# A change to a kernel

A Trainium2 kernel in raw Bass. Each change is traced through the code before it is run; then its result is given, and at the end why.

## The inputs

From the reference program:

~~~python
kernel_name = 'mk_gnn_ffn_d1_gnn_r64_a5ac6f'
~~~

The reference program's inputs, by name, type and shape:

~~~text
x: float32 [10000, 512]
src: int32 [2500]
dst: int32 [2500]
edge_attr_128: float32 [2500, 128]
L0_gnn_W1: float32 [512, 640]
L0_gnn_b1: float32 [512]
L0_gnn_W2: float32 [512, 512]
L0_gnn_b2: float32 [512]
L0_gnn_W_ih: float32 [1536, 512]
L0_gnn_W_hh: float32 [1536, 512]
L0_gnn_b_ih: float32 [1536]
L0_gnn_b_hh: float32 [1536]
L0_gnn_gamma: float32 [512]
L0_gnn_beta: float32 [512]
L0_gnn_run_mean: float32 [512]
L0_gnn_run_var: float32 [512]
L0_ffn_Wg: float32 [512, 8]
L0_ffn_bg: float32 [8]
L0_ffn_W1: float32 [8, 512, 32]
L0_ffn_b1: float32 [8, 32]
L0_ffn_W2: float32 [8, 32, 512]
L0_ffn_b2: float32 [8, 512]
L0_ffn_Ws1: float32 [512, 32]
L0_ffn_bs1: float32 [32]
L0_ffn_Ws2: float32 [32, 512]
L0_ffn_bs2: float32 [512]
~~~

## The kernel

This version passes the check below. Parts that the changes do not touch are left out, as marked.

~~~python
import concourse.bass as bass
from concourse import mybir
F32 = mybir.dt.float32
F32R = mybir.dt.float32r
I32 = mybir.dt.int32
U32 = mybir.dt.uint32
ALU = mybir.AluOpType
ACT = mybir.ActivationFunctionType
AX_X = mybir.AxisListType.X
P = 128
EPS = 1e-5
def gnn_ffn(nc, x, src, dst, dst_rows, attr_t, w1t, b1, w2t, b2, wih_t, whh_t, b_ih, b_hh, gamma, beta,
            run_mean, run_var, wg, bg, ew1, eb1, ew2, eb2, ws1, bs1, ws2, bs2, out):
    N, D = x.shape
    R, EC = src.shape
    NT = N // R
    E = R * EC
    DK = D // P
    K1 = w1t.shape[0] // P
    G3 = 3 * D
    NE = wg.shape[1]
    HE = ew1.shape[1]
    HS = ws1.shape[1]
    HF = HE // NE
    F1 = NE + HE + HS
    KF = 3
# ... lines 27 to 29 left out
    SW = SUP * R
# ... lines 31 to 45 left out
    f1_hi = place("f1_hi", [P, DK, F1], F32R)
    f1_lo = place("f1_lo", [P, DK, F1], F32R)
# ... lines 48 to 50 left out
    bn_shift = place("bn_shift", [R, D])
    hn_bias = place("hn_bias", [R, D])
    f1_bias = place("f1_bias", [R, F1])
# ... lines 54 to 60 left out
    bank = [nc.alloc_psum_tensor(f"bank{k}", [P, 512], F32) for k in range(8)]
    def sem(name):
        return nc.alloc_semaphore(name)
    def wait_from(eng, s, n):
        if not isinstance(n, int) or n > 0:
            eng.wait_ge(s, n)
# ... lines 67 to 184 left out
    FW = KF - 1
# ... lines 186 to 191 left out
    loads += [([
        (lambda s: s[:, 0:DK * F1].rearrange("p (k n) -> p k n", n=F1)[:, :, 0:NE], wgv),
        (lambda s: s[:, 0:DK * F1].rearrange("p (k n) -> p k n", n=F1)[:, :, NE:NE + HE], ew1v),
        (lambda s: s[:, 0:DK * F1].rearrange("p (k n) -> p k n", n=F1)[:, :, NE + HE:F1], ws1v)],
        DK * F1, f1_hi[:, :, :], f1_lo[:, :, :], F1)]
# ... lines 197 to 210 left out
    rows_of_biases = [
        (hn_bias[:, :], b_hh[2 * D:G3]),
        (f1_bias[:, 0:NE], bg), (f1_bias[:, NE:NE + HE], eb1), (f1_bias[:, NE + HE:F1], bs1),
# ... lines 214 to 216 left out
    with nc.Block() as block:
        @block.sync
        def _(sp):
# ... lines 220 to 266 left out
            for n, to in enumerate((bn_scale, bn_shift)):
# ... lines 268 to 276 left out
        def _(pool):
# ... lines 278 to 309 left out
            def add(g, first, last):
                ready = [pool.snap(g * SUP + j + 1) for j in range(first, last)]
                written = [pool.snap(16 * (g * SUP + j + 1)) for j in range(first, last)]
# ... lines 313 to 316 left out
                for j in range(first, last):
                    pool.wait_ge(sums_done, ready[j - first]).then_inc(held["pool"], 1)
                    pool.indirect_dma_start(out=agg, in_=sums[:, j, :], in_offset=None,
                                            out_offset=bass.IndirectOffsetOnAxis(ap=add_at[:, j:j + 1], axis=0),
                                            compute_op=ALU.add).then_inc(scattered, 16)
# ... lines 322 to 333 left out
            pool.tensor_tensor(bn_beta, bn_beta, bn_mean, ALU.subtract).then_inc(bn_step, 1)
# ... lines 335 to 339 left out
            add(0, 0, SUP - 1)
            with pool.Fori(1, NSUP - 2) as g:
# ... lines 342 to 344 left out
                add(g - 1, SUP - 1, SUP)
                add(g, 0, SUP - 1)
            front(NSUP - 1)
            for g in (NSUP - 2, NSUP - 1):
                add(g - 1, SUP - 1, SUP)
                add(g, 0, SUP - 1)
            add(NSUP - 1, SUP - 1, SUP)
        @block.scalar
        def _(act):
            def split_hi(n):
# ... lines 355 to 361 left out
                act.activation(hi, stage[:, n % 2, 0:width].rearrange("p (k n) -> p k n", n=cols), ACT.Copy)\
# ... lines 363 to 370 left out
            def attributes_hi(g1):
                wait_from(act, l1, DK * g1)
                act.wait_ge(attr_in, 16 * (g1 + 1))
                act.activation(m_hi_t[:, K1 - 1, :], attr[:, :], ACT.Copy).then_inc(t_hi, 1)
            def transposed_hi(g1, j):
                act.wait_ge(t_e, SUP * g1 + j + 1)
                act.activation(m_hi_t[:, 0:DK, j * R:(j + 1) * R],
                               bank[2 + j % 2][:, 0:DK * R].rearrange("p (k r) -> p k r", k=DK),
                               ACT.Copy).then_inc(t_hi, 1)
            def layer1(g, b):
# ... lines 381 to 387 left out
                act.activation(r_hi[:, b, :], r32[:, b % 2, :], ACT.Copy).then_inc(r_hi_done, 1)
            def take_sums(g, j):
                act.wait_ge(summed, SUP * g + j + 1)
                wait_from(act, scattered, 16 * (SUP * g + j - SUP + 1))
                act.activation(sums[:, j, :], bank[6 + j % 2][0:R, :], ACT.Copy).then_inc(sums_done, 1)
# ... lines 393 to 395 left out
            def supertile(g, first, last, splits):
# ... lines 397 to 400 left out
                if not last:
# ... lines 402 to 406 left out
                if not last:
# ... lines 408 to 410 left out
                for j in range(SUP):
                    act.wait_ge(msg_done, SUP * g + j + 1)
                    wait_from(act, summed, SUP * g + j - 1)
                    act.activation(msg_hi[:, j % 2, :], msg[:, :], ACT.Copy).then_inc(msg_hi_done, 1)
                    if j < 2 and not last:
# ... lines 416 to 435 left out
        def _(dve):
            def split_lo(n):
                dve.wait_ge(stage_hi, n + 1)
                _, width, hi, lo, cols = loads[n]
                if n == F2_LOAD:
                    dve.wait_ge(staged[n % 2], landed[n])
                    last = stage[:, n % 2, FW * D:KF * D]
                    dve.tensor_copy(f2_last_hi[:, :], last).then_inc(f2_step, 1)
                    dve.wait_ge(f2_step, 1)
                    dve.tensor_tensor(last, last, f2_last_hi[:, :].bitcast(F32), ALU.subtract).then_inc(f2_step, 1)
                    dve.wait_ge(f2_step, 2)
                    dve.tensor_scalar(last, last, is_lo[:, 0:1], None, ALU.mult).then_inc(f2_step, 1)
                    dve.wait_ge(f2_step, 3)
                    dve.scalar_tensor_tensor(f2_hi[:, FW, :], f2_last_hi[:, :].bitcast(F32), is_lo[:, 1:2], last,
                                             ALU.mult, ALU.add).then_inc(f2_step, 1)
                    dve.wait_ge(f2_step, 4)
                    width, hi = FW * D, f2_hi[:, 0:FW, :]
                dve.tensor_tensor(lo, stage[:, n % 2, 0:width].rearrange("p (k n) -> p k n", n=cols),
                                  hi.bitcast(F32), ALU.subtract).then_inc(stage_lo, 1)
# ... lines 455 to 457 left out
            def stats(g1):
# ... lines 459 to 468 left out
                dve.tensor_scalar(ve_e[:, :], mv_e[:, :, 1], EPS, None, ALU.add).then_inc(var_e, 1)
# ... lines 470 to 486 left out
            def slots():
# ... lines 488 to 491 left out
                dve.tensor_scalar(found_f[:, :], found_f[:, :], -1.0, float(E), ALU.mult, ALU.add).then_inc(top_step, 1)
# ... lines 493 to 503 left out
                dve.tensor_scalar(slot_f[:, :], first_place[:, 0:EC], -1.0, float(E), ALU.mult, ALU.add).then_inc(top_step, 1)
                dve.wait_ge(top_step, 10 + GE)
                dve.tensor_copy(slot_i[:, :], slot_f[:, :]).then_inc(top_step, 1)
                dve.tensor_scalar(slot_f[:, :], slot_f[:, :], trash[:, 0:1], None, ALU.subtract).then_inc(add_all_ready, 1)
# ... lines 508 to 511 left out
                dve.tensor_scalar(add_all[:, :], slot_f[:, :], trash[:, 0:1], None, ALU.add).then_inc(add_all_ready, 1)
            def attributes_lo(g1):
                wait_from(dve, l1, DK * g1)
                dve.wait_ge(t_hi, (SUP + 1) * g1 + 1)
                dve.tensor_tensor(m_lo_t[:, K1 - 1, :], attr[:, :], m_hi_t[:, K1 - 1, :].bitcast(F32), ALU.subtract)\
                    .then_inc(t_lo, 1)
            def transposed_lo(g1, j):
                dve.wait_ge(t_hi, (SUP + 1) * g1 + j + 2)
                dve.tensor_tensor(m_lo_t[:, 0:DK, j * R:(j + 1) * R],
                                  bank[2 + j % 2][:, 0:DK * R].rearrange("p (k r) -> p k r", k=DK),
                                  m_hi_t[:, 0:DK, j * R:(j + 1) * R].bitcast(F32), ALU.subtract).then_inc(t_lo, 1)
            def layer1(g, b):
# ... lines 524 to 526 left out
                dve.tensor_tensor(r_lo[:, b, :], r32[:, b % 2, :], r_hi[:, b, :].bitcast(F32), ALU.subtract)\
                    .then_inc(r_lo_done, 1)
            def supertile(g, first, last, splits):
# ... lines 530 to 539 left out
                if not last:
# ... lines 541 to 543 left out
                for j in range(SUP):
# ... lines 545 to 547 left out
                    dve.tensor_tensor(msg[:, :], bank[4 + j % 2][0:R, :], b2_row[:, :], ALU.add).then_inc(msg_done, 1)
# ... lines 549 to 554 left out
                    dve.tensor_tensor(msg_lo[:, :], msg[:, :], msg_hi[:, j % 2, :].bitcast(F32), ALU.subtract)\
                        .then_inc(msg_lo_done, 1)
                    if j < 2 and not last:
# ... lines 558 to 580 left out
            dve.tensor_scalar(is_lo[:, 1:2], is_lo[:, 0:1], -1.0, 1.0, ALU.mult, ALU.add).then_inc(is_lo_step, 1)
            dve.wait_ge(is_lo_step, 5)
            dve.wait_ge(bn_in, 64)
            dve.tensor_scalar(bn_cols[:, 3, :], bn_cols[:, 3, :], EPS, None, ALU.add).then_inc(bn_step, 1)
# ... lines 585 to 601 left out
        def _(pe):
            def transposes(g1, j):
                pe.wait_ge(h_e, SUP * g1 + j + 1)
                wait_from(pe, t_lo, (SUP + 1) * g1 + j if j >= 2 else (SUP + 1) * g1 + j - 1)
                for k in range(DK):
                    last = pe.transpose(bank[2 + j % 2][:, k * R:(k + 1) * R], hs[:, j, k * P:(k + 1) * P],
                                        ident[0:R, 0:R])
                last.then_inc(t_e, 1)
            def layer1(g, b):
# ... lines 611 to 614 left out
                for k in range(K1):
                    for w, m in ((w1_hi, m_hi_t), (w1_hi, m_lo_t), (w1_lo, m_hi_t)):
                        last = pe.matmul(bank[b % 2][:, 0:SW], w[:, k, b * P:(b + 1) * P], m[:, k, :],
                                         start=n == 0, stop=n == 3 * K1 - 1)
                        n += 1
                last.then_inc(l1, 1)
# ... lines 621 to 626 left out
            def layer2(g, j):
                wait_from(pe, msg_done, SUP * g + j - 1)
                n = 0
                for k in range(DK):
                    if j == 0:
                        pe.wait_ge(r_lo_done, DK * g + k + 1)
                    for r, w in ((r_hi, w2_hi), (r_hi, w2_lo), (r_lo, w2_hi)):
                        last = pe.matmul(bank[4 + j % 2][0:R, :], r[:, k, j * R:(j + 1) * R], w[:, k, :],
                                         start=n == 0, stop=n == 3 * DK - 1)
                        n += 1
                last.then_inc(l2, 1)
            def supertile(g, first, last):
# ... lines 639 to 642 left out
                if not last:
# ... lines 644 to 647 left out
                for j in range(SUP):
                    layer2(g, j)
                    if j < 2 and not last:
# ... lines 651 to 689 left out
    with nc.Block() as block:
# ... lines 691 to 736 left out
        def _(act):
            def hi(c, s):
                act.wait_ge(t_a, c + 1)
                wait_from(act, g_prod, 3 * (c - 1))
                act.activation(a_hi[:, s, :], bank[6 + s][:, 0:DK * R], ACT.Copy).then_inc(a_hi_done, 1)
            hi(0, 0)
            for k in range(2):
                act.wait_ge(staged2[k], 16)
                act.activation(whh_hi[:, k, :], stage2[:, k, :], ACT.Copy).then_inc(stage2_hi, 1)
            hi(1, 1)
            for k in range(2, 4):
                act.wait_ge(staged2[k % 2], 32)
                act.activation(whh_hi[:, k, :], stage2[:, k % 2, :], ACT.Copy).then_inc(stage2_hi, 1)
# ... lines 750 to 753 left out
        def _(dve):
            def lo(c, s):
                dve.wait_ge(a_hi_done, c + 1)
                dve.tensor_tensor(a_lo[:, s, :], bank[6 + s][:, 0:DK * R], a_hi[:, s, :].bitcast(F32), ALU.subtract)\
                    .then_inc(a_lo_done, 1)
            def add_bias(c, s, i):
                if not isinstance(i, int) or i > 0:
                    dve.wait_ge(g_stored[s], 16 * i)
                for q in range(3):
                    dve.wait_ge(g_prod, 3 * c + q + 1)
                    dve.tensor_tensor(g_out[:, s, q * D:(q + 1) * D], bank[3 * s + q][0:R, :],
                                      ig_bias[:, q * D:(q + 1) * D], ALU.add).then_inc(g_added, 1)
            def split(k):
                dve.wait_ge(stage2_hi, k + 1)
                dve.tensor_tensor(whh_lo[:, k, :], stage2[:, k % 2, :], whh_hi[:, k, :].bitcast(F32), ALU.subtract)\
# ... lines 769 to 771 left out
            dve.tensor_tensor(ig_bias[:, 0:2 * D], ig_bias[:, 0:2 * D], ig_bhh[:, :], ALU.add).then_inc(bias_done, 1)
# ... lines 773 to 789 left out
        def _(pe):
            def transposes(c, s, i):
                pe.wait_ge(agg_loaded[s], 16 * (i + 1))
                wait_from(pe, a_lo_done, c - 1)
                for k in range(DK):
                    last = pe.transpose(bank[6 + s][:, k * R:(k + 1) * R], agg_in[:, s, k * P:(k + 1) * P],
                                        ident[0:R, 0:R])
                last.then_inc(t_a, 1)
            def product(c, s):
                pe.wait_ge(a_lo_done, c + 1)
                for q in range(3):
                    wait_from(pe, g_added, 3 * (c - 2) + q + 1)
                    n = 0
                    for k in range(DK):
                        for a, w in ((a_hi, wih_hi), (a_hi, wih_lo), (a_lo, wih_hi)):
                            last = pe.matmul(bank[3 * s + q][0:R, :], a[:, s, k * R:(k + 1) * R],
                                             w[:, k, q * D:(q + 1) * D], start=n == 0, stop=n == 3 * DK - 1)
                            n += 1
                    last.then_inc(g_prod, 1)
# ... lines 809 to 825 left out
    x_h = place("x_h", [R, 2, D])
    x_h_b = place("x_h_b", [R, 2, D])
# ... lines 828 to 843 left out
    x1 = place("x1", [R, 2, D])
    h2 = place("h2", [R, 2, D])
    h2_hi = place("h2_hi", [P, DK * R], F32R)
    h2_lo = place("h2_lo", [P, DK * R], F32R)
    f1 = place("f1", [R, F1])
# ... lines 849 to 869 left out
    b_r, b_z, b_n, b_th, b_th2, b_thid, b_f1, b_f2 = bank
# ... lines 871 to 881 left out
    x_h_done = sem("x_h_done")
    x_h_b_done = sem("x_h_b_done")
# ... lines 884 to 888 left out
    z_prod = sem("z_prod")
# ... lines 890 to 893 left out
    z_pre_done = sem("z_pre_done")
# ... lines 895 to 902 left out
    x1_done = sem("x1_done")
    h2_done = sem("h2_done")
    h2_turned = sem("h2_turned")
    h2_hi_done = sem("h2_hi_done")
    h2_lo_done = sem("h2_lo_done")
    f1_prod = sem("f1_prod")
    f1_done = sem("f1_done")
# ... lines 910 to 920 left out
    hid_hi_done = sem("hid_hi_done")
    hid_lo_done = sem("hid_lo_done")
    f2_prod = sem("f2_prod")
    y_done = sem("y_done")
    y_stored = [sem("y_stored0"), sem("y_stored1")]
    x_tiles = x.rearrange("(p t) d -> p t d", t=NT)
    out_tiles = out.rearrange("(p t) d -> p t d", t=NT)
    FIRST = 4
    LOOPS = (NT - 2 - FIRST) // 2
    class Period:
        def __init__(self, i, j):
            self.i, self.j = i, j
            self.t = FIRST + 2 * i + j
        def has(self, k):
            return not isinstance(self.i, int) or 0 <= self.t + k < NT
        def slot(self, k):
            return (self.j + k) % 2
        def turn(self, k):
            return self.i + (FIRST + self.j + k - self.slot(k)) // 2
    def periods(eng, body):
        for j in range(-FIRST - 2, 0):
            body(Period(0, j))
        with eng.Fori(0, LOOPS) as i:
            for j in range(2):
                body(Period(i, j))
        for j in range(4):
            body(Period(LOOPS, j))
    with nc.Block() as block:
        @block.sync
        def _(sp):
            sp.dma_start(node_slot[:, :], slot_of_node.rearrange("(p t) o -> p (t o)", t=NT)).then_inc(table_in, 16)
            def body(p):
                t = p.t
                if not isinstance(p.i, int):
                    tile_x, tile_y = sp.snap(t + 2), sp.snap(t - 2)
                else:
                    tile_x, tile_y = t + 2, t - 2
                if p.has(2):
                    s = p.slot(2)
                    wait_from(sp, x_h_done, t + 1)
                    sp.dma_start(xt[:, s, :], x_tiles[:, bass.ds(tile_x, 1), :].rearrange("p o d -> p (o d)"))\
                        .then_inc(x_in[s], 16)
                if p.has(-2):
                    s = p.slot(-2)
                    sp.wait_ge(y_done, t - 1)
                    sp.dma_start(out_tiles[:, bass.ds(tile_y, 1), :].rearrange("p o d -> p (o d)"), y[:, s, :])\
                        .then_inc(y_stored[s], 16)
            periods(sp, body)
            for s in range(2):
                sp.wait_ge(y_stored[s], 16 * (NT // 2))
        @block.gpsimd
        def _(pool):
            for s in range(2):
                pool.memset(hid[:, s, HE + 3 * V:KF * P], 0.0).then_inc(hid_set, 1)
            pool.memset(extra[:, V - 1:V], 0.5).then_inc(hid_set, 1)
            pool.wait_ge(table_in, 16)
            def gather(p, k):
                s, t = p.slot(k), p.t
                pool.tensor_copy(slot_at[:, s:s + 1], node_slot[:, bass.ds(t + k, 1)]).then_inc(slot_copied, 1)
                pool.wait_ge(slot_copied, t + k + 1).then_inc(held["pool"], 1)
                pool.indirect_dma_start(out=gates[:, s, :], out_offset=None, in_=gates_in,
                                        in_offset=bass.IndirectOffsetOnAxis(ap=slot_at[:, s:s + 1], axis=0),
                                        ).then_inc(gates_loaded[s], 16)
            def norm(p, k, which):
                s = p.slot(k)
                pool.wait_ge(var_done[which], p.t + k + 1)
                pool.tensor_tensor(rstd[which][:, s:s + 1], var_eps[which][:, :], minus_half[0:R, 0:1], ALU.pow)\
                    .then_inc(rstd_done[which], 1)
                pool.wait_ge(rstd_done[which], p.t + k + 1)
                pool.tensor_tensor(shift[which][:, s:s + 1], neg_mean[which][:, :], rstd[which][:, s:s + 1], ALU.mult)\
                    .then_inc(shift_done[which], 1)
                if which == 1:
                    pool.tensor_tensor(one_rstd[:, s:s + 1], rstd[1][:, s:s + 1], ones_col[:, 0:1], ALU.add)\
                        .then_inc(shift_done[which], 1)
            def body(p):
                t = p.t
                if p.has(-1):
                    norm(p, -1, 2)
                if p.has(0):
                    s = p.slot(0)
# ... lines 1001 to 1011 stand in the diff
                    pool.wait_ge(hn_done, t + 1)
                    pool.tensor_tensor(r_hn[:, :], r_gate[:, :], hn[:, s, :], ALU.mult).then_inc(r_hn_done, 1)
                    wait_from(pool, n_done, t)
                    pool.wait_ge(gates_loaded[s], 16 * (p.turn(0) + 1))
                    pool.wait_ge(r_hn_done, t + 1)
                    pool.tensor_tensor(n_pre[:, :], r_hn[:, :], gates[:, s, 2 * D:G3], ALU.add).then_inc(n_pre_done, 1)
                if p.has(0):
                    s = p.slot(0)
                    pool.wait_ge(n_done, t + 1)
# ... lines 1021 to 1032 stand in the diff
            def body(p):
                t = p.t
                if p.has(1):
                    s = p.slot(1)
                    act.wait_ge(shift_done[1], 2 * (t + 2))
                    wait_from(act, h_n_done, t)
                    act.activation(h[:, s, :], xt[:, s, :], ACT.Identity, bias=shift[1][:, s:s + 1],
                                   scale=rstd[1][:, s:s + 1]).then_inc(h_done, 1)
                    wait_from(act, x_h_b_done, t)
                    act.activation(x_h[:, s, :], xt[:, s, :], ACT.Identity, bias=shift[1][:, s:s + 1],
                                   scale=one_rstd[:, s:s + 1]).then_inc(x_h_done, 1)
                if p.has(0):
                    s = p.slot(0)
                    act.wait_ge(n_prod, t + 1)
                    wait_from(act, hn_done, t - 1)
                    act.activation(hn_raw[:, s, :], b_n[0:R, :], ACT.Copy).then_inc(hn_raw_done, 1)
                if p.has(-1):
                    s = p.slot(-1)
                    act.wait_ge(shift_done[2], t)
                    wait_from(act, h2_turned, t - 2)
                    act.activation(h2[:, s, :], x1[:, s, :], ACT.Identity, bias=shift[2][:, s:s + 1],
                                   scale=rstd[2][:, s:s + 1]).then_inc(h2_done, 1)
                if p.has(-2):
                    act.wait_ge(gap_done, t - 1)
                    wait_from(act, comb2_done, t - 2)
                    act.activation(weight[:, 0:1], gap[:, :], ACT.Sigmoid).then_inc(weight_done, 1)
                    act.activation(weight[:, 1:2], gap[:, :], ACT.Sigmoid, scale=-1.0).then_inc(weight_done, 1)
                if p.has(1):
                    s = p.slot(1)
                    act.wait_ge(h_turned, t + 2)
                    wait_from(act, z_prod, t)
                    act.activation(h_hi[:, s, :], b_th[:, 0:DK * R], ACT.Copy).then_inc(h_hi_done, 1)
                if p.has(0):
# ... lines 1066 to 1079 stand in the diff
                    wait_from(act, h_new_done, t - 1)
                    act.activation(n_gate[:, s, :], n_pre[:, :], ACT.Tanh).then_inc(n_done, 1)
                    act.wait_ge(z_pre_done, t + 1)
                    wait_from(act, z_h_n_done, t)
                    act.activation(z_gate[:, :], z_pre[:, :], ACT.Sigmoid).then_inc(z_done, 1)
            periods(act, body)
        @block.vector
        def _(dve):
            dve.wait_ge(hid_set, 3)
            def norm_stats(p, k, which, rows_of):
                t = p.t
                dve.bn_stats(st[which][:, :], rows_of).then_inc(st_done[which], 1)
                dve.wait_ge(st_done[which], t + k + 1).then_inc(held["dve"], 1)
                dve.bn_aggr(mv[which][:, :], st[which][:, :]).then_inc(mv_done[which], 1)
                dve.wait_ge(mv_done[which], t + k + 1)
                wait_from(dve, shift_done[which], (3 - which) * (t + k))
                dve.tensor_scalar(neg_mean[which][:, :], mv[which][:, 0:1], -1.0, None, ALU.mult)
                dve.tensor_scalar(var_eps[which][:, :], mv[which][:, 1:2], EPS, None, ALU.add)\
                    .then_inc(var_done[which], 1)
            def body(p):
                t = p.t
                if p.has(0):
                    s = p.slot(0)
                    dve.wait_ge(r_prod, t + 1)
                    dve.wait_ge(gates_loaded[s], 16 * (p.turn(0) + 1))
                    wait_from(dve, r_done, t)
                    dve.tensor_tensor(r_pre[:, :], b_r[0:R, :], gates[:, s, 0:D], ALU.add).then_inc(r_pre_done, 1)
                if p.has(-2):
                    s = p.slot(-2)
                    dve.wait_ge(weight_done, 2 * (t - 1))
                    dve.wait_ge(comb1_done, 2 * t - 3)
                    dve.tensor_scalar(comb1[:, :], iota8[:, :], top_f[:, 0:1], weight[:, 0:1], ALU.is_equal, ALU.mult)\
                        .then_inc(comb1_done, 1)
                    dve.tensor_scalar(comb2[:, :], iota8[:, :], top_f[:, 1:2], weight[:, 1:2], ALU.is_equal, ALU.mult)\
                        .then_inc(comb2_done, 1)
                    dve.wait_ge(comb1_done, 2 * t - 2)
                    dve.wait_ge(comb2_done, t - 1)
                    wait_from(dve, hid_done, t - 2)
                    dve.tensor_tensor(extra[:, HS:HS + NE], comb1[:, :], comb2[:, :], ALU.add).then_inc(comb_done, 1)
                    dve.tensor_scalar(extra[:, 0:HS], f1[:, NE + HE:F1], 0.0, 0.5, ALU.max, ALU.mult)\
                        .then_inc(shared_done, 1)
                    dve.wait_ge(comb_done, t - 1)
                    wait_from(dve, hid_turned, t - 3)
                    dve.scalar_tensor_tensor(
                        hid[:, s, 0:HE].rearrange("p (e f) -> p e f", e=NE),
                        f1[:, NE:NE + HE].rearrange("p (e f) -> p e f", e=NE), 0.0,
                        extra[:, HS:HS + NE].unsqueeze(2).broadcast_to((R, NE, HF)), ALU.max, ALU.mult)
                    dve.wait_ge(shared_done, t - 1)
                    dve.tensor_copy(extra_hi[:, :], extra[:, :]).then_inc(extra_hi_done, 1)
                    dve.wait_ge(extra_hi_done, t - 1)
                    dve.tensor_copy(hid[:, s, HE:HE + 2 * V].rearrange("p (q v) -> p q v", q=2),
                                    extra_hi[:, :].bitcast(F32).unsqueeze(1).broadcast_to((R, 2, V)))
                    dve.tensor_tensor(hid[:, s, HE + 2 * V:HE + 3 * V], extra[:, :], extra_hi[:, :].bitcast(F32),
                                      ALU.subtract).then_inc(hid_done, 1)
                if p.has(1):
                    s = p.slot(1)
# ... lines 1136 to 1150 stand in the diff
                    wait_from(dve, z_done, t)
                    dve.tensor_tensor(z_pre[:, :], b_z[0:R, :], gates[:, s, D:2 * D], ALU.add).then_inc(z_pre_done, 1)
                if p.has(2):
# ... lines 1154 to 1164 stand in the diff
                    dve.wait_ge(h_n_done, t + 1)
                    dve.tensor_tensor(z_h_n[:, :], z_gate[:, :], h_n[:, :], ALU.mult).then_inc(z_h_n_done, 1)
                    dve.wait_ge(z_h_n_done, t + 1)
# ... lines 1168 to 1173 stand in the diff
                    dve.wait_ge(x1_done, t + 1)
                    norm_stats(p, 0, 2, x1[:, s, :])
                if p.has(-1):
                    s = p.slot(-1)
                    dve.wait_ge(f1_prod, t)
                    dve.tensor_tensor(f1[:, :], b_f1[0:R, 0:F1], f1_bias[:, :], ALU.add).then_inc(f1_done, 1)
                    dve.wait_ge(f1_done, t).then_inc(held["dve"], 1)
                    dve.max(top[:, :], f1[:, 0:NE]).then_inc(top_done, 1)
                    dve.wait_ge(top_done, t)
                    wait_from(dve, weight_done, 2 * (t - 1))
                    dve.tensor_tensor(gap[:, :], top[:, 0:1], top[:, 1:2], ALU.subtract).then_inc(gap_done, 1)
                    dve.max_index(top_i[:, :], top[:, :], f1[:, 0:NE]).then_inc(top_i_done, 1)
                    dve.wait_ge(top_i_done, t)
                    dve.tensor_copy(top_f[:, :], top_i[:, 0:2]).then_inc(comb1_done, 1)
            periods(dve, body)
        @block.tensor
        def _(pe):
            pe.wait_ge(hid_set, 3)
            def gate(s, to, q, k0=0, k1=DK):
                n = 3 * k0
                for k in range(k0, k1):
                    for a, w in ((h_hi, whh_hi), (h_hi, whh_lo), (h_lo, whh_hi)):
                        last = pe.matmul(to[0:R, :], a[:, s, k * R:(k + 1) * R], w[:, k, q * D:(q + 1) * D],
                                         start=n == 0, stop=n == 3 * DK - 1)
                        n += 1
                return last
            def turn(to, rows_of, chunks):
                for k in range(chunks):
                    last = pe.transpose(to[:, k * R:(k + 1) * R], rows_of[:, k * P:(k + 1) * P], ident[0:R, 0:R])
                return last
            def body(p):
                t = p.t
                if p.has(0):
                    s = p.slot(0)
                    pe.wait_ge(h_lo_done, t + 1)
                    wait_from(pe, hn_raw_done, t)
                    gate(s, b_n, 2).then_inc(n_prod, 1)
                    wait_from(pe, r_pre_done, t)
                    gate(s, b_r, 0).then_inc(r_prod, 1)
                if p.has(1):
# ... lines 1214 to 1232 stand in the diff
                    n = 0
                    for k in range(KF - 1):
                        for a, w in ((hid_hi, f2_hi), (hid_hi, f2_lo), (hid_lo, f2_hi)):
                            pe.matmul(b_f2[0:R, :], a[:, k * R:(k + 1) * R], w[:, k, :], start=n == 0, stop=False)
                            n += 1
# ... lines 1238 to 1253 stand in the diff
           L0_ffn_bg, L0_ffn_W1, L0_ffn_b1, L0_ffn_W2, L0_ffn_b2, L0_ffn_Ws1, L0_ffn_bs1, L0_ffn_Ws2, L0_ffn_bs2):
    import numpy as np
    import concourse.bacc as bacc
    from concourse.bass_utils import run_bass_kernel_spmd
    rows, edge_tiles, sup = 125, 20, 4
    src, dst, attr = np.asarray(src), np.asarray(dst), np.asarray(edge_attr_128)
    w1, w2 = np.asarray(L0_ffn_W1), np.asarray(L0_ffn_W2)
    by_row = dst.reshape(rows, edge_tiles)
    arrays = dict(
        x=x, src=src.reshape(rows, edge_tiles), dst=by_row,
        dst_rows=by_row.T.reshape(edge_tiles // sup, sup * rows),
        attr_t=attr.reshape(rows, edge_tiles, -1).transpose(2, 1, 0).reshape(attr.shape[1], -1),
        w1t=np.asarray(L0_gnn_W1).T, b1=np.asarray(L0_gnn_b1).reshape(-1, 128).T, w2t=np.asarray(L0_gnn_W2).T, b2=L0_gnn_b2,
        wih_t=np.asarray(L0_gnn_W_ih).T, whh_t=np.asarray(L0_gnn_W_hh).T, b_ih=L0_gnn_b_ih, b_hh=L0_gnn_b_hh,
        gamma=L0_gnn_gamma, beta=L0_gnn_beta, run_mean=L0_gnn_run_mean, run_var=L0_gnn_run_var,
        wg=L0_ffn_Wg, bg=L0_ffn_bg, ew1=w1.transpose(1, 0, 2).reshape(w1.shape[1], -1),
        eb1=np.asarray(L0_ffn_b1).reshape(-1), ew2=w2.reshape(-1, w2.shape[2]), eb2=L0_ffn_b2,
        ws1=L0_ffn_Ws1, bs1=L0_ffn_bs1, ws2=L0_ffn_Ws2, bs2=L0_ffn_bs2)
    arrays = {f"in_{k}": np.ascontiguousarray(v) for k, v in arrays.items()}
    nc = bacc.Bacc("TRN2", target_bir_lowering=False, num_devices=1)
    args = [nc.dram_tensor(k, v.shape, mybir.dt.from_np(v.dtype), kind="ExternalInput").ap()
            for k, v in arrays.items()]
    out = nc.dram_tensor("out", tuple(np.asarray(x).shape), F32, kind="ExternalOutput").ap()
    gnn_ffn(nc, *args, out)
    result = run_bass_kernel_spmd(nc, [arrays], core_ids=[0])
    return result.results[0]["out"]
~~~

## The check

Each version is built for the chip and then run in the instruction-level simulator with its race detector on. The run must end, and the outputs must be finite and agree with the reference within bounds. A version can fail by a data race, a semaphore race, a deadlock, NaN or inf, wrong values, a read of memory that it has not written, or a refusal by the build. The simulator fills memory that was never written with NaN and refuses most reads of bytes that still belong to an earlier tile.

## Change 1, to the kernel above

~~~diff
--- before.py
+++ after.py
@@ -1001,11 +1001,6 @@
                     pool.wait_ge(hn_raw_done, t + 1)
                     wait_from(pool, r_hn_done, t - 1)
                     pool.tensor_tensor(hn[:, s, :], hn_raw[:, s, :], hn_bias[:, :], ALU.add).then_inc(hn_done, 1)
-                if p.has(1):
-                    s = p.slot(1)
-                    pool.wait_ge(x_h_done, t + 2)
-                    wait_from(pool, x1_done, t)
-                    pool.tensor_tensor(x_h_b[:, s, :], x_h[:, s, :], bn_shift[:, :], ALU.add).then_inc(x_h_b_done, 1)
                 if p.has(0):
                     s = p.slot(0)
                     pool.wait_ge(r_done, t + 1)
@@ -1021,12 +1016,16 @@
                     wait_from(pool, z_h_n_done, t)
                     pool.tensor_tensor(h_n[:, :], h[:, s, :], n_gate[:, s, :], ALU.subtract).then_inc(h_n_done, 1)
                 if p.has(2):
+                    norm(p, 2, 1)
                     if p.has(0):
                         pool.wait_ge(n_pre_done, t + 1)
                         pool.wait_ge(r_pre_done, t + 1)
                         pool.wait_ge(z_pre_done, t + 1).then_inc(held["pool"], 1)
                     gather(p, 2)
-                    norm(p, 2, 1)
+                    s = p.slot(2)
+                    pool.wait_ge(x_h_done, t + 3)
+                    wait_from(pool, x1_done, t + 1)
+                    pool.tensor_tensor(x_h_b[:, s, :], x_h[:, s, :], bn_shift[:, :], ALU.add).then_inc(x_h_b_done, 1)
             periods(pool, body)
         @block.scalar
         def _(act):
@@ -1066,14 +1065,14 @@
                     act.wait_ge(r_pre_done, t + 1)
                     wait_from(act, r_hn_done, t)
                     act.activation(r_gate[:, :], r_pre[:, :], ACT.Sigmoid).then_inc(r_done, 1)
+                if p.has(-1):
+                    act.wait_ge(h2_turned, t)
+                    wait_from(act, f1_prod, t - 1)
+                    act.activation(h2_hi[:, :], b_th2[:, 0:DK * R], ACT.Copy).then_inc(h2_hi_done, 1)
                 if p.has(-2):
                     act.wait_ge(hid_turned, t - 1)
                     wait_from(act, f2_prod, t - 2)
                     act.activation(hid_hi[:, :], b_thid[:, 0:KF * R], ACT.Copy).then_inc(hid_hi_done, 1)
-                if p.has(-1):
-                    act.wait_ge(h2_turned, t)
-                    wait_from(act, f1_prod, t - 1)
-                    act.activation(h2_hi[:, :], b_th2[:, 0:DK * R], ACT.Copy).then_inc(h2_hi_done, 1)
                 if p.has(0):
                     s = p.slot(0)
                     act.wait_ge(n_pre_done, t + 1)
@@ -1136,15 +1135,15 @@
                     dve.wait_ge(h_hi_done, t + 2)
                     dve.tensor_tensor(h_lo[:, s, :], b_th[:, 0:DK * R], h_hi[:, s, :].bitcast(F32), ALU.subtract)\
                         .then_inc(h_lo_done, 1)
+                if p.has(-1):
+                    dve.wait_ge(h2_hi_done, t)
+                    dve.tensor_tensor(h2_lo[:, :], b_th2[:, 0:DK * R], h2_hi[:, :].bitcast(F32), ALU.subtract)\
+                        .then_inc(h2_lo_done, 1)
                 if p.has(-2):
                     dve.wait_ge(hid_hi_done, t - 1)
                     dve.tensor_tensor(hid_lo[:, :], b_thid[:, 0:(KF - 1) * R],
                                       hid_hi[:, 0:(KF - 1) * R].bitcast(F32), ALU.subtract)\
                         .then_inc(hid_lo_done, 1)
-                if p.has(-1):
-                    dve.wait_ge(h2_hi_done, t)
-                    dve.tensor_tensor(h2_lo[:, :], b_th2[:, 0:DK * R], h2_hi[:, :].bitcast(F32), ALU.subtract)\
-                        .then_inc(h2_lo_done, 1)
                 if p.has(0):
                     s = p.slot(0)
                     dve.wait_ge(z_prod, t + 1)
@@ -1154,11 +1153,6 @@
                     s = p.slot(2)
                     dve.wait_ge(x_in[s], 16 * (p.turn(2) + 1))
                     norm_stats(p, 2, 1, xt[:, s, :])
-                if p.has(-2):
-                    s = p.slot(-2)
-                    dve.wait_ge(f2_prod, t - 1)
-                    wait_from(dve, y_stored[s], 16 * p.turn(-2))
-                    dve.tensor_tensor(y[:, s, :], b_f2[0:R, :], x1[:, s, :], ALU.add).then_inc(y_done, 1)
                 if p.has(0):
                     s = p.slot(0)
                     dve.wait_ge(z_done, t + 1)
@@ -1168,6 +1162,13 @@
                     dve.tensor_tensor(h_new[:, :], z_h_n[:, :], n_gate[:, s, :], ALU.add).then_inc(h_new_done, 1)
                     dve.wait_ge(h_new_done, t + 1)
                     dve.tensor_tensor(scaled[:, :], h_new[:, :], bn_scale[:, :], ALU.mult).then_inc(scaled_done, 1)
+                if p.has(-2):
+                    s = p.slot(-2)
+                    dve.wait_ge(f2_prod, t - 1)
+                    wait_from(dve, y_stored[s], 16 * p.turn(-2))
+                    dve.tensor_tensor(y[:, s, :], b_f2[0:R, :], x1[:, s, :], ALU.add).then_inc(y_done, 1)
+                if p.has(0):
+                    s = p.slot(0)
                     dve.wait_ge(scaled_done, t + 1)
                     dve.wait_ge(x_h_b_done, t + 1)
                     dve.tensor_tensor(x1[:, s, :], scaled[:, :], x_h_b[:, s, :], ALU.add).then_inc(x1_done, 1)
@@ -1214,19 +1215,29 @@
                     pe.wait_ge(h_done, t + 2)
                     wait_from(pe, h_lo_done, t + 1)
                     turn(b_th, h[:, p.slot(1), :], DK).then_inc(h_turned, 1)
+                if p.has(0):
+                    wait_from(pe, z_pre_done, t)
+                    gate(p.slot(0), b_z, 1, 0, 1)
                 if p.has(-1):
                     pe.wait_ge(h2_done, t)
                     wait_from(pe, h2_lo_done, t - 1)
                     turn(b_th2, h2[:, p.slot(-1), :], DK).then_inc(h2_turned, 1)
                 if p.has(0):
-                    wait_from(pe, z_pre_done, t)
-                    gate(p.slot(0), b_z, 1, 0, DK // 2)
+                    gate(p.slot(0), b_z, 1, 1, DK).then_inc(z_prod, 1)
                 if p.has(-2):
                     pe.wait_ge(hid_done, t - 1)
                     wait_from(pe, hid_lo_done, t - 2)
                     turn(b_thid, hid[:, p.slot(-2), :], KF).then_inc(hid_turned, 1)
-                if p.has(0):
-                    gate(p.slot(0), b_z, 1, DK // 2, DK).then_inc(z_prod, 1)
+                if p.has(-1):
+                    pe.wait_ge(h2_lo_done, t)
+                    wait_from(pe, f1_done, t - 1)
+                    n = 0
+                    for k in range(DK):
+                        for a, w in ((h2_hi, f1_hi), (h2_hi, f1_lo), (h2_lo, f1_hi)):
+                            last = pe.matmul(b_f1[0:R, 0:F1], a[:, k * R:(k + 1) * R], w[:, k, :],
+                                             start=n == 0, stop=n == 3 * DK - 1)
+                            n += 1
+                    last.then_inc(f1_prod, 1)
                 if p.has(-2):
                     pe.wait_ge(hid_lo_done, t - 1)
                     wait_from(pe, y_done, t - 2)
@@ -1238,16 +1249,6 @@
                     last = pe.matmul(b_f2[0:R, :], hid_hi[:, (KF - 1) * R:KF * R], f2_hi[:, KF - 1, :],
                                      start=False, stop=True)
                     last.then_inc(f2_prod, 1)
-                if p.has(-1):
-                    pe.wait_ge(h2_lo_done, t)
-                    wait_from(pe, f1_done, t - 1)
-                    n = 0
-                    for k in range(DK):
-                        for a, w in ((h2_hi, f1_hi), (h2_hi, f1_lo), (h2_lo, f1_hi)):
-                            last = pe.matmul(b_f1[0:R, 0:F1], a[:, k * R:(k + 1) * R], w[:, k, :],
-                                             start=n == 0, stop=n == 3 * DK - 1)
-                            n += 1
-                    last.then_inc(f1_prod, 1)
             periods(pe, body)
 def kernel(x, src, dst, edge_attr_128, L0_gnn_W1, L0_gnn_b1, L0_gnn_W2, L0_gnn_b2, L0_gnn_W_ih, L0_gnn_W_hh,
            L0_gnn_b_ih, L0_gnn_b_hh, L0_gnn_gamma, L0_gnn_beta, L0_gnn_run_mean, L0_gnn_run_var, L0_ffn_Wg,
~~~

### Trace

1. The hunks, in order.
- Pool: the `x_h_b` add leaves its place after `hn` (tile t+1). In the `p.has(2)` block, `norm(p, 2, 1)` now precedes the gates waits and `gather`. `x_h_b` for tile t+2 follows, with waits `x_h_done` t+3 and `x1_done` t+1.
- ACT: `h2_hi` (bank `b_th2`) now precedes `hid_hi` (bank `b_thid`).
- DVE: `h2_lo` precedes `hid_lo`. `y` moves from before `z_h_n` to between `scaled` and `x1`.
- PE: the `b_z` group is split into chunk 0 and chunks 1 to 3, around the `b_th2` transposes. The `hid` transposes follow. The `b_f1` product now precedes the `b_f2` product.

2. Start of the pool stream. `Period(0, -6)` gives t = -2, so `has(2)` holds for tile 0. Pool runs `norm` for tile 0, and `shift_done[1]` reaches 2. It gathers tile 0 and waits for `x_h_done` 1. ACT has nothing at t = -2. At t = -1 it waits for `shift_done[1]` 2*(t+2) = 2, which holds, and produces x_h tile 0, so `x_h_done` becomes 1. Had `norm` followed the new wait, the two engines would have blocked each other, but it comes first. The first trip goes through.

3. Middle trip, t = 4. Pool waits at its end for `x_h_done` 7, which is tile 6, issued by ACT in period 5. Can ACT get there without pool's period 5?
- In period 4 ACT needs `h_turned`, `r_pre_done` 5, `h2_turned`, `hid_turned`, `n_pre_done` 5 and `z_pre_done` 5. Pool's share (`hn`, `r_hn`, `n_pre`, and `norm(p, -1, 2)` for tile 3) is earlier in its period 4.
- At the head of period 5 it needs `shift_done[1]` 14. Norm for tile 6 gives 2*7 = 14 just before. It also needs `h_n_done` 5, from pool period 4 before the wait, and `x_h_b_done` 5, which covers tiles 0 to 4. Pool wrote tile 4 in period 2.

The chain closes without the next pool trip.

4. The other pool wait is `x1_done` 5 at t = 4. DVE issues x1 tile 4 late in period 4. It needs `x_h_b_done` 5 (pool period 2) and `z_done` 5. It now also sits behind `f2_prod` 3, the last PE product of period 4. PE period 4 needs `h_done` 6 (ACT head of period 4), `h2_done` 4, `hid_done` 3, `h2_lo_done` 4 and `hid_lo_done` 3. All of these come from ACT or DVE code before x1. The gates waits in pool need only `r_pre` and `z_pre` of tile 4 from DVE, also before x1; `n_pre` is pool's own, from earlier in period 4. `norm_stats(p, 2, 1)` waits for `shift_done[1]` 2*(t+2) = 12, tile 5, from pool period 3. No cycle.

5. Buffer reuse of `x_h_b`. Tile 6 takes slot 0, last used by tile 4, whose reader is x1 tile 4. `x1_done` 5 covers that read. At t = -2 and -1 the value is -1 and 0, so `wait_from` emits nothing, correctly, as tiles 0 and 1 are first uses. At t = 0, `x1_done` 1 protects tile 2. `x_h` is also two slots deep: ACT writing tile t+1 waits for `x_h_b_done` t, which covers tile t-1. That holds.

6. What did the removed waits also protect? `norm(p, 2, 1)` overwrites `rstd[1]`, `shift[1]` and `one_rstd` in the slot of tile t, which ACT read for `h` and `x_h`. Formerly `x_h_done` t+2 stood earlier in the period. Now pool's previous period ended with `x_h_done` (t-1)+3 = t+2, the same value. At t = 0 that is 2, so tile 0's reads are finished. `neg_mean` and `var_eps` are guarded by `var_done` and `shift_done` inside `norm` and `norm_stats`.

7. `norm(p, -1, 2)` overwrites `rstd[2]` of tile t-3, read by ACT's h2 in period t-2. Does anything before it cover that read? Pool waited for `hn_raw_done` t in period t-1, and that ACT instruction follows h2 of period t-2. ACT is strict FIFO according to the Trainium skill's TensorE page. The remaining wait closes it.

8. Gather. `gates` slot reuse still has `n_pre_done`, `r_pre_done` and `z_pre_done` immediately before `gather(p, 2)`. `slot_at[:, s]` was last read by the gather of tile t, whose `gates_loaded[s]` pool has awaited before `n_pre`. Moving `norm` ahead touches neither buffer.

9. The end. The last `has(2)` is at t = NT-3 and writes x_h_b tile NT-1. It waits for `x_h_done` NT and `x1_done` NT-2. ACT's `has(1)` at t = NT-2 supplies NT. DVE at t = NT-3 supplies NT-2. Counts of `x_h_b_done` reach NT, as before.

10. DVE: `y` now reads `x1[:, s]` of tile t-2 immediately before x1 writes tile t into the same slot. Formerly `scaled_done` t+1 also implied that y had finished, as scaled was issued after it. Now it does not. Is an in-order read followed by a write on DVE a race? The passing code has the same form: `dve.tensor_copy(slot_i[:, :], slot_f[:, :])` is followed with no wait by a `tensor_scalar` that writes `slot_f`. The VectorE page warns about read-after-write on one engine; it also says that a next op does not start until the pipe empties where it is held. Its hazard there is stale data for a later reader. Here the later instruction writes and the earlier one reads, the FIFO order runs the right way, and the intact `slot_f` pair passes the detector. The x1 inputs `scaled` and `x_h_b` have their own waits, and `norm_stats` waits for `x1_done`.

11. Cross-engine readers of x1 tile t-2: ACT's h2 in period t-1, before z_gate of period t. DVE's `z_done` t+1 precedes x1, so it is covered. SP stores y only after `y_done` t-1, and y itself keeps `y_stored[s]`.

12. PE group in `b_z`. The first call runs k = 0 with n = 0 to 2 and starts the group. The second begins at n = 3*1 = 3, and `stop` falls at n = 3*DK-1. Between them PE writes only `b_th2`, a different entry of `bank`, so no start flag clears `b_z`'s bits. `z_pre_done` t guards the first call, and `z_prod` is on the last matmul.

13. Does z before the hid turn, and f1 before f2, form a cycle? ACT's h2_hi waits for `h2_turned`, which PE issues before any hid work. DVE's h2_lo follows h2_hi, and f1 then needs `h2_lo_done` t. ACT's hid_hi waits for `hid_turned`, issued by PE before f1. DVE's hid_lo follows, and f2 runs. Each engine has the same new order, h2 then hid. Under the old ACT order f1 could also have run; nothing points backwards.

14. Guards in those banks: `b_th2` by `h2_lo_done` t-1, `b_thid` by `hid_lo_done` t-2, `b_f1` by `f1_done` t-1, `b_f2` by `y_done` t-2. `h2_hi` is guarded by `f1_prod` t-1 and `hid_hi` by `f2_prod` t-2. None relied on f1 coming after f2: DVE's y waits for `f2_prod` t-1 itself. In the tail, t = NT and NT+1, the `has` tests pair identically on each engine.

15. Weighing. No wait lacks its increment, and no overwritten slot lacks its ordering. The riskiest access is the new x_h_b write for tile t+2, closed by `wait_from(pool, x1_done, t + 1)`. The adjacent y and x1 pair is second, resting on DVE order. The forecast is that the check is passed.

Verdict before the run: it passes the check (chance of passing: 88 in 100).

### Result

The version failed with a data race.

~~~text
RaceCondition: Single-core race (core 0)
WRITE(x1_2371) without proper synchronization with prior op READ(x1_2371) which is DVE instruction #346, but this WRITE is only synchronized with DVE instructions through #345.
Prior Instruction I-3182 : DVE TensorTensor wait:S[f2_prod]>=1 out=[dt.float32@y_2381_set:[[1024, 125], [1, 512]]] in=[dt.float32@bank7_set:[[512, 125], [1, 512]], dt.float32@x1_2371_set:[[1024, 125], [1, 512]]] op=AluOpType.add  update:S[y_done]++1
Current Instruction I-3185 : DVE TensorTensor wait:S[x_h_b_done]>=3 out=[dt.float32@x1_2371_set:[[1024, 125], [1, 512]]] in=[dt.float32@scaled_2370_set:[[512, 125], [1, 512]], dt.float32@x_h_b_2354_set:[[1024, 125], [1, 512]]] op=AluOpType.add  update:S[x1_done]++1
~~~

## Trying a fix

The current instruction, I-3185, is the `x1` add for tile 2, since it waits for `x_h_b_done` 3. The prior one, I-3182, is the `y` add for tile 0, with `f2_prod` 1, which reads `x1[:, 0, :]`. Both use slot 0. Change 1 moved `y` below `scaled`, so `y` is DVE #346, while the wait for `scaled_done` 3 covers DVE only through #345. Formerly `y` preceded `z_h_n` and `scaled`, and that wait covered it. Step 10 saw the lost cover but took issue order for enough. The repair must make `x1` wait for the read to complete. `y` of tile t-2 raises `y_done` to t-1, and that count keeps the new placement. The other moved reads and writes printed keep covering waits.

~~~diff
--- before.py
+++ after.py
@@ -1171,4 +1171,5 @@
                     s = p.slot(0)
                     dve.wait_ge(scaled_done, t + 1)
+                    wait_from(dve, y_done, t - 1)
                     dve.wait_ge(x_h_b_done, t + 1)
                     dve.tensor_tensor(x1[:, s, :], scaled[:, :], x_h_b[:, s, :], ALU.add).then_inc(x1_done, 1)
~~~

At t = 2 the wait is for `y_done` 1, which I-3182 supplies just before; at t = 0 and 1 nothing is emitted. At t = NT-1 it asks for NT-2, supplied in the same period, so no deadlock arises. Only DVE increments `y_done`, in order. The `x1` add then stands behind three waits, as `r_pre` does. A second race hidden by the first is the main risk, but the moved `h2`, `f1` and `x_h_b` accesses trace clean. Chance of passing: 92 in 100.

The patched version passed the check.

The run confirms that the added wait on `y_done` closes the reported pair and that the moved hunks together bring out no second fault; the patched version was not run on a chip. The patch cures the fault: it orders the `x1` write after that one read. Every move of the change stays. What it gives up is any overlap of the `y` and `x1` adds. The printed code shows another place to mend: with `y` issued just ahead of `scaled`, the wait for `scaled_done` would cover its read again. That version was not run.

## Why change 1 failed

The message gives the rule for this pair: the DVE write needs a wait that covers the earlier DVE read, and queue order alone does not count. Before the change, the wait for `scaled_done` gave that cover, because `scaled` was issued after `y`. The wait for `x_h_b_done` never gave it, since pool raises that count for tile t without waiting for this `y` or for anything that follows it.

Harm on a chip is unclear. The Trainium skill's VectorE page measures stale data for a read after a write, which is the other order, and says that an unheld next op starts earlier.

The trace in hindsight. Step 10 went wrong. It found the exact pair and saw that `scaled_done` no longer implied `y`, then closed it with "the FIFO order runs the right way, and the intact `slot_f` pair passes the detector". Issue order was taken for completion, and the VectorE page's text on held instructions was used without showing that the x1 add is held.

The `slot_f` pair is also a different form: its second instruction is in place, with `slot_f` as both output and input, while the x1 add does not read `x1`. Why the detector accepts that pair is not settled by the printed code, so it could not clear a plain overwrite.

The printed lines showed the gap: of the waits between `y` and the x1 write, none depends on `y`. Step 15 repeats the error: its "no overwritten slot lacks its ordering" is false for the `x1` slot, and so is its forecast. Step 4 says that x1 "now also sits behind `f2_prod` 3", but `y` with that wait stood ahead of x1 on DVE before the change too; its finding of no cycle stands, and the patched version ran to the end. Steps 5, 6 and 12 to 14, on slot reuse and the PE banks, hold on recount.

To carry over. When a read is moved later on a DVE queue, check that some wait before the next write of that slot still depends, directly or through another engine, on the completion of the read or of a later compute instruction on that queue, or that an explicit drain stands between the two. An in-place neighbour that passes is no evidence for a plain overwrite.
